# A change to a kernel

A Trainium2 kernel in raw Bass. Each change is traced through the code before it is run; then its result is given, and at the end why.

## The inputs

The reference program's inputs, by name, type and shape:

~~~text
L0_attn_hidden_states: float32 [4, 256, 256]
L0_attn_position_ids: int32 [4, 256]
L0_attn_q_w: float32 [256, 256]
L0_attn_k_w: float32 [256, 256]
L0_attn_v_w: float32 [256, 256]
L0_attn_o_w: float32 [256, 256]
L0_attn_W1: float32 [32, 8, 8]
L0_attn_b1: float32 [32, 1, 8]
L0_attn_ttt_norm_weight: float32 [32, 8]
L0_attn_ttt_norm_bias: float32 [32, 8]
L0_attn_ttt_lr_weight: float32 [32, 1, 256]
L0_attn_ttt_lr_bias: float32 [32, 1]
L0_attn_learnable_token_idx: float32 [16]
L0_attn_post_norm_weight: float32 [256]
L0_attn_post_norm_bias: float32 [256]
L0_ffn_router_gate: float32 [8, 256]
L0_ffn_expert_gate_up: float32 [8, 256, 256]
L0_ffn_expert_down: float32 [8, 128, 256]
~~~

## The kernel

This version passes the check below. Parts that the changes do not touch are left out, as marked.

~~~python
import concourse.bass as bass
from concourse import mybir
from contextlib import ExitStack
F32 = mybir.dt.float32
U32 = mybir.dt.uint32
ALU = mybir.AluOpType
ACT = mybir.ActivationFunctionType
AX = mybir.AxisListType
P = 128
B, L, HS = 4, 256, 256
NH, HD, K = 32, 8, 16
NG = 8
GT = L // NG
KC = HS // P
HH = P // HD
C1 = HD + 1
NE, NI = 8, 128
NF = 2 * B
NS = NF * NE // 2
SLOTS = [0, 3, 5, 5, 5, 5, 5, 4]
SMALL_WIDTHS = dict(ident=P, gam_row=HS, w0=C1 * HD, gam=HD, bet=HD, lrb=1, lti=K, inv=K, bet_row=HS, iota=NE, bmask=4,
                    cmask=4, mask_tok=GT, mask_last=GT, post_w=KC, post_b=KC, sel=P)
SMALL, SMALL_N = {}, 0
# ... lines 24 to 26 left out
EARLY_N = SMALL["bet_row"][0]
EPS, EPS_IN = 1e-6, 1e-5
F32R = mybir.dt.float32r
TOP = 0xFFFFF000
BR = P + 1
RT = NH + NE
def build(nc, x_bt_d, small_d, wkv_d, wq_d, wlrt_d, gup_d, down_d, wo_d, out_d):
    wblk_d = nc.dram_tensor("w_blocks", [B * KC * BR, P], F32, kind="Internal")
    share_d = nc.dram_tensor("shares", [NF * NE, P], F32, kind="Internal")
    with ExitStack() as ctx:
        def sb(name, shape, dt=F32):
            return ctx.enter_context(nc.sbuf_tensor(name, shape, dt))
        def sem(name):
            return ctx.enter_context(nc.semaphore(name))
        bank = [ctx.enter_context(nc.psum_tensor(f"bank{i}", [P, 512], F32)) for i in range(8)]
# ... lines 42 to 45 left out
        wo = sb("wo", [P, KC, HS])
# ... lines 47 to 51 left out
        def part(name):
            a, n = SMALL[name]
            return small[:, a:a + n]
# ... lines 55 to 85 left out
        xqm = sb("xqm", [P, 2, KC, B, 4, GT])
        KP = sb("KP", [P, 2, C1, GT])
        KT = sb("KT", [P, 2, GT, C1])
        QP = sb("QP", [P, 2, GT, HD])
# ... lines 90 to 95 left out
        T = sb("T", [P, 4, HD * K])
        XX = sb("XX", [P, K, HD + 1])
        S = sb("S", [P, 3, K])
# ... lines 99 to 103 left out
        W = bank[3][:, P:P + HD * C1]
# ... lines 105 to 110 left out
        A = sb("A", [P, 2, 4, KC * B * GT])
# ... lines 112 to 124 left out
        G = sb("G", [P, NF, HS])
        pe_warm = sb("pe_warm", [P, 256])
        warm = sb("warm", [P, 2 * NG + 2])
        xqb = sb("xqb", [P, 2, B, HS])
        zc = x_bt[:, :, :].rearrange("p (u b) c -> p u (b c)", u=2)
        yn = xn[:, :, :].rearrange("p (u b) c -> p u b c", u=2)
        biasr = xn[0:4, :, :].rearrange("p (u b) c -> p u (b c)", u=2)
        x_tok = xkT[:, :, :, :].rearrange("p k j t -> p (k j t)").rearrange("p (f c) -> p f c", c=HS)
        zsq = wkv[:, :, :, :].rearrange("p w k c -> p w (k c)")
        zg = sb("zg", [P, 2, 512])
        zv = sb("zv", [P, 2, 64])
        zs = zr = zv
        o = zg
        ostat = sb("ostat", [P, B, 6])
        omv = sb("omv", [P, B, 2])
        osd = sb("osd", [P, B])
        ors = sb("ors", [P, B])
        yT = xqm[:, :, :, :, :, :].rearrange("p u k j b t -> p u k j b t")
        def flat(a):
            return a.rearrange("p a b c -> p (a b c)") if len(a.shape) == 4 else a.rearrange("p a b -> p (a b)")
        sgpad_flat = sgpad[:, :, :, :, :].rearrange("p r h b d -> p (r h b d)")
        gup = (sgpad_flat, flat(G[:, :, :]))
        tops = (flat(x_bt[:, :, :]), flat(A[:, :, :, :]), xn_top)
        splits = [(gup[0], flat(gup_hi[:, 0]), flat(gup_lo[:, 0])), (gup[1], flat(gup_hi[:, 1]), flat(gup_lo[:, 1])),
                  (flat(xnT[:, :, :, :]), flat(xn_hi[:, :, :, :]), flat(xn_lo[:, :, :, :]))]
        names = """keys0 warm x_0 x_a x_b small small2 wkv wq wlrt gup0 gup1 down wo xt
            dve0 pool0 var std rin nmean xc xna xn0 xn xnT xnTc kch kchc qch qchc eta etaT sig wt
            pair0k pair0 pair0T rows rowsc xqb rmax onehot gap s12 wx tok kts
            zero_w zero_d top hi split queries pair pair_done targets sc scored mask masked chain vrc rstd sg w wrow w_saved w_loaded b_saved
            sgT sgp z0 z zc shareTp shareTc share_d share00 share01 share10 share11 gu gact gw h y g
            zg zv zs zr orow post0 osum ov os yn yTp yTa yTv o res fin out"""
        S_ = {n: sem("s_" + n) for n in names.split()}
        ROWS = slice(0, P)
        block = ctx.enter_context(nc.Block())
        def f_bank(f):
            return (2, 6, 4, 5, 3, 7, 0, 1)[f]
        def y_rows(f, k):
            if f < 4:
                return bank[2][:, 256 * (f % 2) + P * k:256 * (f % 2) + P * k + P]
            return bank[f_bank(f)][:, P * k:P * k + P]
        @block.sync
        def _(sp):
            sp.dma_start(x_bt[0:P // 2, 0, :], x_bt_d[0:P // 2, 0, :]).then_inc(S_["x_0"], 16)
            sp.dma_start(small[:, 0:EARLY_N], small_d[:, 0:EARLY_N]).then_inc(S_["small"], 16)
            sp.dma_start(x_bt[:, 1:4, :], x_bt_d[:, 1:4, :]).then_inc(S_["x_a"], 16)
            sp.dma_start(x_bt[:, 4:8, :], x_bt_d[:, 4:8, :]).then_inc(S_["x_b"], 16)
            sp.dma_start(wq[:, :, :], wq_d).then_inc(S_["wq"], 16)
            for k in range(KC):
                sp.dma_start(gup[k], gup_d[:, k]).then_inc(S_[f"gup{k}"], 16)
            sp.wait_ge(S_["zero_w"], 1)
            sp.dma_start(bass.AP(wblk_d, 0, [[P, P], [BR * P, B * KC], [1, P]]), wblk[:, 0, :, :]).then_inc(S_["zero_d"], 16)
            sp.dma_start(down[:, :, :], down_d).then_inc(S_["down"], 16)
            sp.dma_start(wo[:, :, :], wo_d).then_inc(S_["wo"], 16)
            sp.wait_ge(S_["zero_d"], 16)
            def save_w(j):
                sp.wait_ge(S_["wrow"], j + 1)
                if j:
                    sp.wait_ge(S_["w_loaded"], 16 * j)
                sp.dma_start(bass.AP(wblk_d, 0, [[HD * P + HD, P], [P, HD], [1, HD]]),
                             wrow[:, 0:HD * HD].rearrange("p (c d) -> p c d", d=HD)).then_inc(S_["w_saved"], 16)
            def load_w(j):
                sp.wait_ge(S_["w_saved"], 16 * (j + 1))
                if j >= 2:
                    sp.wait_ge(S_["z0"], j - 1)
                sp.dma_start(wblk[:, j % 2, :, :],
                             bass.AP(wblk_d, 0, [[P, P], [BR * P, B * KC], [1, P]])).then_inc(S_["w_loaded"], 16)
            def save_b(j):
                if j:
                    sp.wait_ge(S_["b_saved"], 64 * j)
                else:
                    sp.wait_ge(S_["xnT"], 5)
                for b in range(B):
                    sp.dma_start(biasr[j % 4:j % 4 + 1, j // 4, :].rearrange("p (h b d) -> p b h d", b=B, d=HD)[:, b],
                                 wrow[b * NH:b * NH + NH, HD * HD:]).then_inc(S_["b_saved"], 16)
            def load_shares(pair):
                if pair >= 2:
                    sp.wait_ge(S_["h"], 8 * (pair - 1))
                for half in range(2):
                    sp.dma_start(share[:, pair % 2, 4 * half:4 * half + 4, :],
                                 bass.AP(share_d, (4 * half * NF + 2 * pair) * P, [[0, P], [NF * P, 4], [1, 2 * P]])
                                 ).then_inc(S_[f"share{pair % 2}{half}"], 16)
# ... lines 206 to 208 left out
            for j in range(NG):
# ... lines 210 to 215 left out
                if j == 0:
                    sp.wait_ge(S_["shareTc"], 1)
                    sp.dma_start(bass.AP(share_d, 0, [[P, NF], [NF * P, NE], [1, P]]), shareT[:, :]).then_inc(S_["share_d"], 16)
                    sp.wait_ge(S_["share_d"], 16)
                    load_shares(0)
                    load_shares(1)
                if j in (2, 4):
                    load_shares(1 + j // 2)
                if j == 7:
                    sp.wait_ge(S_["sc"], 4 * NG)
                    sp.dma_start(x_tok[:, :, :], x_bt_d).then_inc(S_["xt"], 16)
            for f in range(0, NF, 2):
                sp.wait_ge(S_["fin"], f + 2)
                sp.dma_start(out_d[:, f:f + 2, :], G[:, f:f + 2, :]).then_inc(S_["out"], 16)
            sp.wait_ge(S_["out"], 16 * NF // 2)
        @block.gpsimd
        def _(pool):
            mask_bc = mask[:, :].unsqueeze(1).broadcast_to([P, KC * B, GT])
            def mask_scores(j, i):
                pool.wait_ge(S_["scored"], 4 * j + i)
                scores = A[:, j % 2, i - 1, :].rearrange("p (h t) -> p h t", t=GT)
                pool.tensor_tensor(scores, scores, mask_bc, ALU.mult).then_inc(S_["masked"], 1)
            pool.memset(pe_warm[:, :], 0.0).then_inc(S_["warm"], 1)
            pool.memset(KP[:, :, HD, :], 1.0).then_inc(S_["pool0"], 1)
            pool.memset(KT[:, :, :, HD], 1.0).then_inc(S_["pool0"], 1)
            pool.memset(wblk[:, 0, :, :], 0.0).then_inc(S_["zero_w"], 1)
            n = [2]
            def link(ins):
                n[0] += 1
                ins.then_inc(S_["pool0"], 1)
                pool.wait_ge(S_["pool0"], n[0])
            def centre(full, tree, m):
                v = full.rearrange("p (m d) -> p m d", d=HD)
                t4 = tree.rearrange("p (m d) -> p m d", d=4)
                link(pool.tensor_tensor(t4, v[:, :, 0:4], v[:, :, 4:8], ALU.add))
                link(pool.tensor_tensor(t4[:, :, 0:2], t4[:, :, 0:2], t4[:, :, 2:4], ALU.add))
                link(pool.tensor_tensor(t4[:, :, 0:1], t4[:, :, 0:1], t4[:, :, 1:2], ALU.add))
                link(pool.tensor_scalar(t4[:, :, 0:1], t4[:, :, 0:1], -1.0 / HD, 0.0, ALU.mult, ALU.add))
                return pool.tensor_tensor(v, v, t4[:, :, 0:1].broadcast_to([P, m, HD]), ALU.add)
            pool.wait_ge(S_["small"], 16)
            link(pool.tensor_tensor(gb[:, :], gam, bet, ALU.mult))
            link(centre(gb[:, :], gbtree[:, :], 1))
            def normalise_input(first, end, count):
                pool.wait_ge(S_["rin"], count)
                for j in range(first, end):
                    pool.tensor_scalar(xn[:, j, :], x_bt[:, j, :], mv[:, j, 0:1], rstd_in[:, j:j + 1],
                                       ALU.subtract, ALU.mult).then_inc(S_["xn"], 1)
            def bias_targets(j):
                pool.wait_ge(S_["pair_done"] if j else S_["pair0T"], j or 1)
                if j:
                    pool.tensor_copy(KT[:, j % 2, :, 0:HD], KP[:, j % 2, 0:HD, :].rearrange("p c t -> p t c")).then_inc(S_["kts"], 1)
                q = QP[:, j % 2, :, :]
                pool.tensor_tensor(q, q, gb[:, :].unsqueeze(1).broadcast_to([P, GT, HD]), ALU.add).then_inc(S_["targets"], 1)
            def masked_queries(j):
                pool.wait_ge(S_["qchc"], 2 + 2 * (j // 4))
                if j >= 2:
                    pool.wait_ge(S_["sc"], 4 * (j - 1))
                for h in range(4):
                    pool.tensor_scalar(xqm[:, j % 2, :, :, h, :], xqT[:, :, :, GT * j:GT * j + GT],
                                       cmask[:, h:h + 1], 0.0, ALU.mult, ALU.add).then_inc(S_["queries"], 1)
            def hidden_product(i):
                pair, e = divmod(i, NE)
                pool.wait_ge(S_["gact"], 2 * i + 1)
                if i:
                    pool.wait_ge(S_["h"], i)
                if i % 4 == 0:
                    pool.wait_ge(S_[f"share{pair % 2}{e // 4}"], 16 * (pair // 2 + 1))
                pool.tensor_tensor(gw[:, :], gate[:, i % 2, :], share[:, pair % 2, e, :], ALU.mult).then_inc(S_["gw"], 1)
                pool.wait_ge(S_["gw"], i + 1)
                pool.wait_ge(S_["gact"], 2 * i + 2)
                if i >= 2:
                    pool.wait_ge(S_["y"], i - 1)
                pool.tensor_tensor(hT[:, i % 2, :], gw[:, :], up[:, i % 2, :], ALU.mult).then_inc(S_["h"], 1)
            def half_scale(u):
                for k in range(2):
                    pool.wait_ge(S_["zc"], 4 * u + 4)
                    if u:
                        pool.wait_ge(S_["yn"], 2 * (k + 1))
                    pool.tensor_tensor(zg[:, k, :].rearrange("p (b c) -> p b c", c=HS),
                                       zc[:, u, 512 * k:512 * k + 512].rearrange("p (b c) -> p b c", c=HS),
                                       gam_row.unsqueeze(1).broadcast_to([P, 2, HS]), ALU.mult).then_inc(S_["zg"], 1)
            def pad_grads(j):
                pool.wait_ge(S_["sgT"], j + 1)
                if j >= 2:
                    pool.wait_ge(S_["z"], 2 * (j - 1))
                for hf in range(KC):
                    heads = slice(HH * hf, HH * hf + HH)
                    pool.tensor_tensor(sgpad[:, j % 2, heads, :, :],
                                       sgT[:, :].rearrange("p (h d) -> p h d", d=HD)[:, heads].unsqueeze(2)
                                       .broadcast_to([P, HH, B, HD]),
                                       bmask.unsqueeze(1).unsqueeze(3).broadcast_to([P, HH, B, HD]),
                                       ALU.mult).then_inc(S_["sgp"], 1)
            def residual(f):
                if f < 2:
                    pool.wait_ge(S_["osum"], f + 1)
                else:
                    pool.wait_ge(S_["yn"], 2 * B)
                pool.wait_ge(S_["res"], f + 1)
                pool.tensor_tensor(G[:, f, :], G[:, f, :], x_tok[:, f, :], ALU.add).then_inc(S_["fin"], 1)
            def lower_half(n):
                full, hi, lo = splits[n]
                pool.wait_ge(S_["hi"], n + 1)
                pool.tensor_tensor(lo.bitcast(F32R), full, hi, ALU.subtract).then_inc(S_["split"], 1)
            def lower_tiles(first, end):
                pool.wait_ge(S_["hi"], 3)
                pool.tensor_tensor(xn_lo[:, :, first:end, :].bitcast(F32R), xnT[:, :, first:end, :], xn_hi[:, :, first:end, :],
                                   ALU.subtract).then_inc(S_["split"], 1)
            def score_masks():
                pool.wait_ge(S_["tok"], 1)
                link(pool.tensor_scalar(mask2[:, :], mask_last, tok[:, K - 1:K], 0.0, ALU.mult, ALU.add))
                link(pool.tensor_tensor(mask[:, :].rearrange("p (m t) -> p m t", t=K),
                                        mask_tok.rearrange("p (m t) -> p m t", t=K),
                                        tok[:, :].unsqueeze(1).broadcast_to([P, 2, K]), ALU.mult))
                link(pool.tensor_tensor(mask[:, :], mask[:, :], mask2[:, :], ALU.add))
            def routes():
                pool.wait_ge(S_["rmax"], 1)
                pool.tensor_tensor(gap[:, :], mx[:, :, 0], mx[:, :, 1], ALU.subtract).then_inc(S_["gap"], 1)
            def route_weights():
                pool.wait_ge(S_["onehot"], 2)
                pool.wait_ge(S_["s12"], 2)
                for k in range(2):
                    link(pool.tensor_tensor(oh[:, k, :, :], oh[:, k, :, :],
                                            s12[:, k, :].unsqueeze(2).broadcast_to([P, NF, NE]), ALU.mult))
                pool.tensor_tensor(wexp[:, :, :], oh[:, 0, :, :], oh[:, 1, :, :], ALU.add).then_inc(S_["wx"], 1)
# ... lines 340 to 355 left out
            def query_bias(n):
                pool.wait_ge(S_["rowsc"], 4)
                for i in range(n, n + 2):
                    rows = xqb[:, i // B, i % B, :]
                    pool.tensor_tensor(rows, rows, bet_row, ALU.add).then_inc(S_["xqb"], 1)
            def first_half_rows():
                for k in range(2):
                    pool.wait_ge(S_["zr"], k + 1)
                    pool.wait_ge(S_["zg"], k + 1)
                    rows = o[:, k, :].rearrange("p (a d) -> p a d", d=HD)
                    link(pool.tensor_tensor(rows, rows, zr[:, k, :].unsqueeze(2).broadcast_to([P, 64, HD]), ALU.mult))
                    pool.wait_ge(S_["xqb"], 2 * B)
                    pool.tensor_tensor(o[:, k, :], o[:, k, :],
                                       xqb[:, 0, 2 * k:2 * k + 2, :].rearrange("p b c -> p (b c)"), ALU.add).then_inc(S_["orow"], 1)
            slot = 0
            for j in range(1, NG):
# ... lines 372 to 376 left out
                else:
                    pad_grads(j - 1)
                    hidden_product(slots.pop(0))
                mask_scores(j, 1)
                if 1 < j < NG - 1:
                    bias_targets(j + 1)
                if j > 1:
                    mask_scores(j, 2)
                    hidden_product(slots.pop(0))
                else:
                    hidden_product(slots.pop(0))
                    mask_scores(j, 2)
                if j == 6:
                    first_half_rows()
                mask_scores(j, 3)
                hidden_product(slots.pop(0))
                mask_scores(j, 4)
                if j + 1 < NG:
                    masked_queries(j + 1)
                if 1 < j < 6:
                    query_bias(2 * (j - 2))
                if j == 5:
                    half_scale(0)
                for i in slots:
                    hidden_product(i)
            pad_grads(NG - 1)
            half_scale(1)
            pool.wait_ge(S_["xt"], 16)
            for f in range(NF):
                residual(f)
        @block.scalar
        def _(act):
            act.dma_start(x_bt[P // 2:P, 0, :], x_bt_d[P // 2:P, 0, :]).then_inc(S_["x_0"], 16)
            act.dma_start(wkv[:, :, :, :], wkv_d).then_inc(S_["wkv"], 16)
            act.dma_start(wlrt[:, :, :], wlrt_d).then_inc(S_["wlrt"], 16)
            act.dma_start(small[:, EARLY_N:], small_d[:, EARLY_N:]).then_inc(S_["small2"], 16)
            def input_std(n, first, end):
                act.wait_ge(S_["var"], n + 1)
                if n == 0:
                    act.wait_ge(S_["dve0"], 4)
                act.activation(std_in[:, first:end], mv[:, first:end, 1], ACT.Sqrt,
                               bias=eps_in[:, 0:1]).then_inc(S_["std"], 1)
            def normalise_early():
                act.wait_ge(S_["nmean"], 1)
                for j in range(1, 4):
                    act.activation(xn[:, j, :], x_bt[:, j, :], ACT.Identity, bias=nmean[:, j - 1:j]).then_inc(S_["xc"], 1)
                act.wait_ge(S_["rin"], 2)
                for j in range(1, 4):
                    act.wait_ge(S_["xc"], j)
                    act.activation(xn[:, j, :], xn[:, j, :], ACT.Copy, scale=rstd_in[:, j:j + 1]).then_inc(S_["xna"], 1)
            def xn_out0():
                act.wait_ge(S_["xnT"], 1)
                act.copy(xnT[:, :, 0, :], bank[4][:, 0:KC * P].rearrange("p (k t) -> p k t", k=KC)).then_inc(S_["xnTc"], 1)
            def xn_out(banks, count, first, end):
                for k in range(KC):
                    act.wait_ge(S_["xnT"], count + k)
                    act.copy(xnT[:, k, first:end, :].rearrange("p j t -> p (j t)"),
                             bank[banks[k]][:, 0:P * (end - first)]).then_inc(S_["xnTc"], 1)
            def keys_out(n, banks, first, end):
                for hf in range(KC):
                    act.wait_ge(S_["kch"], 2 * n + hf + 1)
                    act.copy(xkT[:, hf, first:end, :].rearrange("p j t -> p (j t)"),
                             bank[banks[hf]][:, P * (first % 4):P * (first % 4) + P * (end - first)]).then_inc(S_["kchc"], 1)
            def queries_out(u):
                for hf in range(KC):
                    act.wait_ge(S_["qch"], 2 * u + hf + 1)
                    act.copy(xqT[:, hf, :, P * u:P * u + P].rearrange("p b (j t) -> p j b t", t=GT),
                             bank[hf][:, :].rearrange("p (j b t) -> p j b t", j=4, b=B)).then_inc(S_["qchc"], 1)
            def rates(n, first, end):
                act.wait_ge(S_["etaT"], n + 1)
                if n == 0:
                    act.wait_ge(S_["small"], 16)
                act.activation(sig[:, GT * first:GT * end], eta[:, GT * first:GT * end], ACT.Sigmoid,
                               bias=lrb).then_inc(S_["sig"], 1)
            def query_rows(u):
                for i in range(2 * u, 2 * u + 2):
                    act.wait_ge(S_["rows"], i + 1)
                    act.copy(xqb[:, u, :, P * (i % 2):P * (i % 2) + P],
                             bank[4 + 2 * (i % 2)][:, :].rearrange("p (b c) -> p b c", b=B)).then_inc(S_["rowsc"], 1)
            def high_half(n):
                act.wait_ge(S_["top"], n + 1)
                act.copy(splits[n][1].bitcast(F32R), tops[n]).then_inc(S_["hi"], 1)
            def scores_out(j, i):
                act.wait_ge(S_["sc"], 4 * j + i)
                act.activation(A[:, j % 2, i - 1, :], bank[2][:, 0:256], ACT.Identity,
                               bias=one[:, 0:1]).then_inc(S_["scored"], 1)
            def step_std(n):
                act.wait_ge(S_["vrc"], n + 1)
                act.activation(sv[:, :], sxx[:, :], ACT.Sqrt, scale=1.0 / HD).then_inc(S_["rstd"], 1)
            def expert_slot(i):
                if i >= 10 and i % NE == 2:
                    output_rows(i // NE - 1)
                if i < NS:
                    bk = bank[4 + i % 2]
                    act.wait_ge(S_["gu"], i + 1)
                    if i >= 2:
                        act.wait_ge(S_["h"], i - 1)
                    act.activation(gate[:, i % 2, :], bk[:, 0:2 * P], ACT.Silu).then_inc(S_["gact"], 1)
                    act.activation(up[:, i % 2, :], bk[:, 2 * P:4 * P], ACT.Copy).then_inc(S_["gact"], 1)
            def output_rows(pair):
                act.wait_ge(S_["y"], NE * (pair + 1))
                act.activation(G[:, 2 * pair:2 * pair + 2, :].rearrange("p f c -> p (f c)"), bank[7][:, :], ACT.Silu).then_inc(S_["g"], 1)
            def preload_sqrt(n):
                act.activation(warm[:, n:n + 1], eps[:, :], ACT.Sqrt)
            def half_out(u):
                if u:
                    act.wait_ge(S_["zv"], 2)
                views = (zsq.rearrange("p w (k h d) -> p (w k) h d", k=2, d=HD),
                         x_bt[:, 4 * u:4 * u + 4, :].rearrange("p b (h d) -> p b h d", d=HD))
                for view, func in zip(views, (ACT.Square, ACT.Copy)):
                    for k in range(2):
                        if func == ACT.Square:
                            act.wait_ge(S_["z"], 8 * u + 6 + k + 1)
                        act.activation(view[:, :, HH * k:HH * k + HH, :].rearrange("p b h d -> p h b d"),
                                       bank[k][:, :].rearrange("p (h b d) -> p h b d", b=B, d=HD), func
                                       ).then_inc(S_["zc"], 1)
            def norm_z(u):
                for k in range(2):
                    act.wait_ge(S_["zv"], 2 * u + k + 1)
                    act.activation(zs[:, k, :], zv[:, k, :], ACT.Sqrt, bias=eps[:, 0:1], scale=1.0 / HD).then_inc(S_["zs"], 1)
            def norm_o(u):
                for k in range(2):
                    act.wait_ge(S_["ov"], 2 * u + k + 1)
                    act.activation(osd[:, 2 * k:2 * k + 2], omv[:, 2 * k:2 * k + 2, 1], ACT.Sqrt,
                                   bias=eps[:, 0:1]).then_inc(S_["os"], 1)
            def post_rows(f):
                act.wait_ge(S_["yTp"], f + 1)
                for k in range(KC):
                    act.activation(yT[:, f // B, k, :, f % B, :],
                                   y_rows(f, k).rearrange("p (j t) -> p j t", t=GT), ACT.Identity,
                                   scale=post_w[:, k:k + 1], bias=post_b[:, k:k + 1]).then_inc(S_["yTa"], 1)
            input_std(0, 0, 1)
            xn_out0()
            rates(0, 0, 1)
            preload_sqrt(0)
            input_std(1, 1, 4)
# ... lines 513 to 532 left out
            act.wait_ge(S_["shareTp"], 1)
            act.copy(shareT[:, :], bank[5][0:NF * NE, 0:P]).then_inc(S_["shareTc"], 1)
            act.wait_ge(S_["hi"], 2)
            scores_out(0, 1)
# ... lines 537 to 569 left out
                    step_std(2 * j + 2)
                if j == 4:
                    scores_out(j, 4)
                for i in slots:
                    expert_slot(i)
            act.wait_ge(S_["small2"], 16)
            preload_sqrt(0)
            half_out(1)
            norm_z(1)
            output_rows(3)
            preload_sqrt(0)
            norm_o(1)
            post_rows(4)
            post_rows(5)
        @block.vector
        def _(v):
            n0 = [0]
            def link(ins, semaphore=S_["dve0"], count=n0):
                count[0] += 1
                ins.then_inc(semaphore, 1)
                v.wait_ge(semaphore, count[0])
            link(v.memset(eps_in[:, :], EPS_IN))
            link(v.memset(eps[:, :], EPS))
            link(v.memset(one[:, :], 1.0))
            link(v.memset(XX[:, :, HD:], HD * EPS))
            def input_stats(sem_name, first, end):
                v.wait_ge(S_[sem_name], 16 if first else 32)
                for j in range(first, end):
                    ins = v.bn_stats(stats[:, j, :], x_bt[:, j, :])
                link(ins)
                for j in range(first, end):
                    ins = v.bn_aggr(mv[:, j, :], stats[:, j, :])
                ins.then_inc(S_["var"], 1)
            def input_rstd(n, first, end):
                v.wait_ge(S_["std"], n + 1)
                v.reciprocal(rstd_in[:, first:end], std_in[:, first:end]).then_inc(S_["rin"], 1)
# ... lines 606 to 625 left out
            def token_rates():
                link(v.tensor_tensor(tok[:, :], inv, lti, ALU.add))
                link(v.tensor_scalar(tok[:, :], tok[:, :], 0.0, None, ALU.max))
                v.tensor_scalar(ntok[:, :], tok[:, K - 1:K], -1.0, None, ALU.mult).then_inc(S_["tok"], 1)
                v.wait_ge(S_["tok"], 1)
            rows_out = bank[7][:, 0:NG * RT].rearrange("p (j e) -> p j e", e=RT)
            def rates_to_pairs(n, first, end):
                v.wait_ge(S_["eta"], n + 1)
                v.transpose(eta[:, GT * first:GT * end].rearrange("p (j t) -> p j t", t=GT),
                            rows_out[:, first:end, 0:NH]).then_inc(S_["etaT"], 1)
            def keys_by_token(ring, rows):
                return v.transpose(KT[:, ring, :, 0:HD].rearrange("p t c -> p c t"), rows.rearrange("p (h c) -> p c h", c=HD))
            def keys_by_channel(ring, rows):
                return v.transpose(KP[:, ring, 0:HD, :], rows.rearrange("p (h c) -> p c h", c=HD))
            def targets_by_token(ring, rows):
                return v.transpose(QP[:, ring, :, :].rearrange("p t c -> p c t"), rows.rearrange("p (h c) -> p c h", c=HD))
            def group_to_pairs(ring, bk):
                keys_by_channel(ring, bk[:, 0:256])
                return targets_by_token(ring, bk[:, 256:512])
            def route_choices():
# ... lines 646 to 658 left out
                for k in range(2):
                    v.tensor_tensor(oh[:, k, :, :], iota.unsqueeze(1).broadcast_to([P, NF, NE]),
                                    mif[:, :, k:k + 1].broadcast_to([P, NF, NE]), ALU.is_equal).then_inc(S_["onehot"], 1)
            OPS = 18
            def minibatch(j, ring, m, fill, last=False):
# ... lines 664 to 702 left out
                done(6)
                v.tensor_reduce(sxx[:, :], XX[:, :, :], AX.X, ALU.add).then_inc(S_["vrc"], 1)
                done(7)
                v.tensor_reduce(S[:, :, :], T[:, 1:4, :].rearrange("p k (t d) -> p k t d", d=HD), AX.X,
# ... lines 707 to 717 left out
                done(11)
                v.tensor_reduce(S[:, 1, :], rs[:, :, :].rearrange("p k t -> p t k"), AX.X, ALU.add).then_inc(chain, 1)
                done(12)
                v.tensor_tensor(aq, q, b3(rr[:, 0, :]), ALU.mult).then_inc(chain, 1)
# ... lines 722 to 749 left out
            def upper_half(n):
                if n < 2:
                    v.wait_ge(S_[f"gup{n}"], 16)
                else:
                    v.wait_ge(S_["xnTc"], 5)
                if n == 0:
                    v.wait_ge(S_["xna"], 3)
                    v.wait_ge(S_["xn"], 4)
                full = splits[n][0]
                v.tensor_scalar(tops[n].bitcast(U32), full.bitcast(U32), TOP, None, ALU.bitwise_and).then_inc(S_["top"], 1)
            def group(j, ring, fills=lambda m, i: None, last=False):
                def next_pairs(i):
                    if i == 0 and not last:
                        v.wait_ge(S_["pair"], j + 1)
                        first = isinstance(j, int) and j == 1
                        group_to_pairs(1 - ring, bank[5 if first else 6]).then_inc(S_["pair_done"], 1)
                    fills(0, i)
                minibatch(j, ring, 0, next_pairs)
                minibatch(j, ring, 1, lambda i: fills(1, i), last)
                gradients_out(j)
            def gradients_out(j):
                if not isinstance(j, int) or j:
                    v.wait_ge(S_["sgp"], 2 * j)
                v.transpose(sgT[:, :].rearrange("p (h d) -> p d h", d=HD),
                            sgb[:, :, :].rearrange("p d t -> p (d t)")).then_inc(S_["sgT"], 1)
            def half_variance(u):
                for k in range(2):
                    v.wait_ge(S_["zc"], 4 * u + 2)
                    v.tensor_reduce(zv[:, k, :], zsq[:, k, :].rearrange("p (a d) -> p a d", d=HD), AX.X,
                                    ALU.add).then_inc(S_["zv"], 1)
            def first_half_factors():
                for k in range(2):
                    v.wait_ge(S_["zs"], k + 1)
                    v.reciprocal(zr[:, k, :], zs[:, k, :]).then_inc(S_["zr"], 1)
            def row_stats(k):
                for b in range(2):
                    ins = v.bn_stats(ostat[:, 2 * k + b, :], o[:, k, HS * b:HS * b + HS])
                link(ins, S_["post0"], post_count)
                for b in range(2):
                    ins = v.bn_aggr(omv[:, 2 * k + b, :], ostat[:, 2 * k + b, :])
                ins.then_inc(S_["ov"], 1)
            def first_half_stats():
                for k in range(2):
                    v.wait_ge(S_["orow"], k + 1)
                    row_stats(k)
            def second_half_rows(k):
                p0 = post_count
                v.wait_ge(S_["zs"], 3 + k)
                link(v.reciprocal(zr[:, k, :], zs[:, k, :]), S_["post0"], p0)
                v.wait_ge(S_["zg"], 3 + k)
                link(v.tensor_tensor(o[:, k, :].rearrange("p (a d) -> p a d", d=HD),
                                     zg[:, k, :].rearrange("p (a d) -> p a d", d=HD),
                                     zr[:, k, :].unsqueeze(2).broadcast_to([P, 64, HD]), ALU.mult), S_["post0"], p0)
                v.tensor_tensor(o[:, k, :], o[:, k, :],
                                xqb[:, 1, 2 * k:2 * k + 2, :].rearrange("p b c -> p (b c)"), ALU.add).then_inc(S_["osum"], 1)
                v.wait_ge(S_["osum"], k + 1)
                row_stats(k)
            def post_rows(f):
                v.wait_ge(S_["yTp"], f + 1 if f >= 4 else f // 2 * 2 + 2)
                for k in range(KC):
                    v.tensor_scalar(yT[:, f // B, k, :, f % B, :],
                                    y_rows(f, k).rearrange("p (j t) -> p j t", t=GT),
                                    post_w[:, k:k + 1], post_b[:, k:k + 1], ALU.mult, ALU.add).then_inc(S_["yTv"], 1)
            def half_normalise(u, k):
                v.wait_ge(S_["os"], 2 * u + k + 1)
                link(v.reciprocal(ors[:, 2 * k:2 * k + 2], osd[:, 2 * k:2 * k + 2]), S_["post0"], post_count)
                for b in range(2):
                    i = 2 * k + b
                    v.tensor_scalar(yn[:, u, i, :], o[:, k, HS * b:HS * b + HS], omv[:, i, 0:1], ors[:, i:i + 1],
                                    ALU.subtract, ALU.mult).then_inc(S_["yn"], 1)
            def gate_rows(first, end):
                for f in range(first, end):
                    v.wait_ge(S_["o"], f + 1)
                    v.wait_ge(S_["g"], f // 2 + 1)
                    v.tensor_tensor(G[:, f, :], bank[f_bank(f)][:, 256:512], G[:, f, :], ALU.mult).then_inc(S_["res"], 1)
            post_count = [0]
            def first_fills(i):
                if i == 0:
                    input_stats("x_a", 1, 4)
                    v.wait_ge(S_["var"], 2)
                    v.tensor_scalar(nmean[:, :], mv[:, 1:4, 0], -1.0, None, ALU.mult).then_inc(S_["nmean"], 1)
                    v.wait_ge(S_["pair0"], 1)
                    targets_by_token(0, bank[5][:, 0:256]).then_inc(S_["pair0T"], 1)
                    keys_by_channel(0, bank[6][:, 0:256])
                    input_rstd(1, 1, 4)
                elif i == 1:
                    token_rates()
                    input_stats("x_b", 4, 8)
                    v.wait_ge(S_["sig"], 1)
                elif i == 3:
                    input_rstd(2, 4, 8)
            def second_fills(i):
                if i == 0:
                    v.wait_ge(S_["pair"], 1)
                    group_to_pairs(1, bank[6]).then_inc(S_["pair_done"], 1)
                elif i == 1:
                    upper_half(0)
                    upper_half(1)
                    upper_half(2)
                elif i == 2:
                    rates_to_pairs(1, 1, NG)
# ... lines 851 to 858 left out
            def routes_and_rates(m, i):
                if (m, i) == (0, 0):
                    route_choices()
                if (m, i) == (0, 1):
                    v.wait_ge(S_["sig"], 2)
# ... lines 864 to 867 left out
            def first_half_a(m, i):
                if (m, i) == (0, 1):
                    half_variance(0)
                if (m, i) == (1, 1):
                    first_half_factors()
            def first_half_b(m, i):
                if (m, i) == (0, 1):
                    first_half_stats()
                if (m, i) == (1, 1):
                    half_normalise(0, 0)
                    half_normalise(0, 1)
            group(6, 0, first_half_a)
            group(7, 1, first_half_b, last=True)
            v.wait_ge(S_["small2"], 16)
            post_rows(0)
            post_rows(1)
            half_variance(1)
            post_rows(2)
            post_rows(3)
            second_half_rows(0)
            gate_rows(0, 2)
            second_half_rows(1)
            half_normalise(1, 0)
            half_normalise(1, 1)
            gate_rows(2, 4)
            post_rows(6)
            post_rows(7)
            gate_rows(4, NF)
        @block.tensor
        def _(pe):
            pe.wait_ge(S_["warm"], 1)
            for _ in range(7):
                pe.matmul(bank[2][:, 0:256], pe_warm[:, 0:P], pe_warm[:, :], start=True, stop=True)
            pe.wait_ge(S_["small"], 16)
            def xn_channels(banks, first, end):
                for k in range(KC):
                    for j in range(first, end):
                        pe.wait_ge(S_["xna"] if j < 4 else S_["xn"], j if j < 4 else j - 3)
                        ins = pe.transpose(bank[banks[k]][:, P * (j - first):P * (j - first) + P], xn[:, j, P * k:P * k + P], ident)
                    ins.then_inc(S_["xnT"], 1)
            def channels(w, banks, u, name, first=0, end=4):
                for hf in range(KC):
                    for k in range(KC):
                        ins = pe.matmul(bank[banks[hf]][:, P * first:P * end], w[:, k, P * hf:P * hf + P],
                                        xnT[:, k, 4 * u + first:4 * u + end, :].rearrange("p j t -> p (j t)"),
                                        start=(k == 0), stop=(k == KC - 1))
                    ins.then_inc(S_[name], 1)
            def rates(first, end):
                for j in range(first, end):
                    for k in range(KC):
                        ins = pe.matmul(bank[7][:, RT * j:RT * j + RT], xnT[:, k, j, :], wlrt[:, k, :],
                                        start=(k == 0), stop=(k == KC - 1))
                ins.then_inc(S_["eta"], 1)
            def pair_rows(j, bk):
                for hf in range(KC):
                    pe.transpose(bk[:, P * hf:P * hf + P], xkT[:, hf, j, :], ident)
                return target_rows(j, bk[:, 256:512])
            def target_rows(j, rows):
                for k in range(KC):
                    ins = pe.matmul(rows, xnT[:, k, j, :], wt[:, k, :], start=(k == 0), stop=(k == KC - 1))
                return ins
            def key_rows(j, rows):
                for k in range(KC):
                    ins = pe.matmul(rows, xnT[:, k, j, :], wk[:, k, :], start=(k == 0), stop=(k == KC - 1))
                return ins
            def next_pair_rows(j):
                pe.wait_ge(S_["pair_done"], j - 1)
                pair_rows(j, bank[6]).then_inc(S_["pair"], 1)
# ... lines 936 to 949 left out
            def query_rows(u):
                pe.wait_ge(S_["qchc"], 2 * (u + 1))
                if u:
                    pe.wait_ge(S_["rowsc"], 2)
                else:
                    pe.wait_ge(S_["xnTc"], 5)
                    pe.wait_ge(S_["pair_done"], 1)
                for hf in range(KC):
                    for b in range(B):
                        ins = pe.transpose(bank[4 + 2 * hf][:, P * b:P * b + P], xqT[:, hf, b, P * u:P * u + P], ident)
                    ins.then_inc(S_["rows"], 1)
            def share_rows():
                pe.wait_ge(S_["wx"], 1)
                pe.wait_ge(S_["pair_done"], 2)
                pe.transpose(bank[5][0:NF * NE, 0:P], wexp[:, :, :].rearrange("p f e -> p (f e)"), ident).then_inc(S_["shareTp"], 1)
            def expert_slot(i):
                if i < NS:
# ... lines 967 to 995 left out
            def group_start(j):
# ... lines 997 to 999 left out
                if j == 4:
                    pe.wait_ge(S_["zc"], 4)
                rows_j = slice(32 * (j % 4), 32 * (j % 4) + 32)
                for hf in range(KC):
# ... lines 1004 to 1008 left out
            def group_end(j):
                pe.wait_ge(S_["masked"], 4 * (j + 1))
                rows_j = slice(32 * (j % 4), 32 * (j % 4) + 32)
                for h in range(NH):
# ... lines 1013 to 1016 left out
                    ins = pe.matmul(bank[hf][rows_j, 4 * HD * r:4 * HD * r + 4 * HD], A[:, j % 2, q, c:c + GT],
                                    sgpad[:, j % 2, h, :, :].rearrange("p b d -> p (b d)"),
                                    start=False, stop=(j % 4 == 3 and r == HH - 1), skip_group_check=True)
                    if r == HH - 1:
                        ins.then_inc(S_["z"], 1)
            def half_bias(u):
                pe.wait_ge(S_["small2"], 16)
                pe.wait_ge(S_["b_saved"], 256 * (u + 1))
                for k in range(2):
                    pe.matmul(bank[k][:, :], sel, biasr[:, u, 512 * k:512 * k + 512],
                              start=False, stop=False, skip_group_check=True)
            def post_channels(f):
                pe.wait_ge(S_["yn"], f + 1)
                if f == 0:
                    pe.wait_ge(S_["scored"], 4 * NG)
                if f == 2:
                    pe.wait_ge(S_["yTv"], 4)
                if f == 4:
                    pe.wait_ge(S_["sgT"], NG)
                if f == 5:
                    pe.wait_ge(S_["g"], NF // 2)
                for k in range(KC):
                    ins = pe.transpose(y_rows(f, k), yn[:, f // 4, f % 4, P * k:P * k + P], ident)
                ins.then_inc(S_["yTp"], 1)
            def project(f):
                if f < B:
                    pe.wait_ge(S_["yTv"], 8)
                else:
                    pe.wait_ge(S_["yTa"], 4)
                    pe.wait_ge(S_["yTv"], 12)
                for k in range(KC):
                    ins = pe.matmul(bank[f_bank(f)][:, 256:512], yT[:, f // B, k, f % B].rearrange("p b t -> p (b t)"), wo[:, k, :],
                                    start=(k == 0), stop=(k == KC - 1))
                ins.then_inc(S_["o"], 1)
            pe.wait_ge(S_["xn0"], 1)
            for k in range(KC):
                ins = pe.transpose(bank[4][:, P * k:P * k + P], xn[:, 0, P * k:P * k + P], ident)
            ins.then_inc(S_["xnT"], 1)
            pe.wait_ge(S_["wkv"], 16)
            pe.wait_ge(S_["xnTc"], 1)
            key_rows(0, bank[6][:, 0:256]).then_inc(S_["pair0k"], 1)
# ... lines 1058 to 1114 left out
            group_end(NG - 1)
            post_channels(2)
            post_channels(3)
            expert_slot(NS)
            expert_slot(NS + 1)
            pe.wait_ge(S_["wo"], 16)
            pe.wait_ge(S_["gact"], 2 * NS)
            for f in range(4):
                project(f)
            def zero_products(count):
                for _ in range(count):
                    pe.matmul(bank[1][:, 0:256], pe_warm[:, 0:P], pe_warm[:, :], start=True, stop=True)
            pe.wait_ge(S_["zc"], 8)
            pe.wait_ge(S_["ov"], 3)
            zero_products(4)
            pe.wait_ge(S_["ov"], 4)
            zero_products(1)
            for f in range(4, NF):
                post_channels(f)
            for f in range(4, NF):
                project(f)
def kernel(**inputs):
    import numpy as np
    import concourse.bacc as bacc
    from concourse.bass_utils import run_bass_kernel_spmd
    a = {k: np.ascontiguousarray(w) for k, w in inputs.items()}
    def in_major(w):
        return w.T.reshape(KC, P, -1).transpose(1, 0, 2)
    def rep(w):
        return np.broadcast_to(w.reshape(1, -1), (P, w.size))
    def pairs(w):
        return np.broadcast_to(w.reshape(1, NH, -1), (B, NH, w.size // NH)).reshape(P, -1)
    x = a["L0_attn_hidden_states"]
    gu = a["L0_ffn_expert_gate_up"].reshape(NE, KC, P, NI, 2).transpose(2, 1, 0, 4, 3).reshape(P, KC, NE, 2 * NI)
    p = np.arange(P)
    s, t = p[:, None] % GT, np.arange(GT)[None, :]
    parts = {
        "gam": pairs(a["L0_attn_ttt_norm_weight"]), "bet": pairs(a["L0_attn_ttt_norm_bias"]),
        "w0": np.concatenate([pairs(a["L0_attn_W1"]), pairs(a["L0_attn_b1"])], 1),
        "lrb": pairs(a["L0_attn_ttt_lr_bias"]),
        "gam_row": rep(a["L0_attn_ttt_norm_weight"]), "bet_row": rep(a["L0_attn_ttt_norm_bias"]),
        "lti": rep(a["L0_attn_learnable_token_idx"]), "inv": rep(1.0 / np.arange(1, K + 1)),
        "iota": rep(np.arange(NE)), "bmask": p[:, None] // GT == np.arange(4)[None, :],
        "cmask": p[:, None] // HD % 4 == np.arange(4)[None, :],
        "mask_tok": ((s // K == t // K) & (s <= t)) * -1.0, "mask_last": (s // K < t // K) * -1.0,
        "post_w": a["L0_attn_post_norm_weight"].reshape(KC, P).T,
        "post_b": a["L0_attn_post_norm_bias"].reshape(KC, P).T,
        "ident": np.eye(P), "sel": p[:, None] == p[None, :] // GT,
    }
    arrays = {
        "x_bt": x.reshape(B, NG, GT, HS).transpose(0, 2, 1, 3).reshape(P, NG, HS),
        "small": np.concatenate([np.asarray(parts[k], np.float32) for k in SMALL], 1),
        "wkv": np.stack([in_major(a["L0_attn_k_w"]), in_major(a["L0_attn_v_w"])], 1),
        "wq": in_major(a["L0_attn_q_w"]),
        "wlrt": np.concatenate([in_major(a["L0_attn_ttt_lr_weight"].reshape(NH, HS)), in_major(a["L0_ffn_router_gate"])], 2),
        "gup": gu.reshape(P, KC, NE * 2 * NI), "down": a["L0_ffn_expert_down"].transpose(1, 0, 2), "wo": in_major(a["L0_attn_o_w"]),
    }
    arrays = {f"in_{k}": np.ascontiguousarray(w, dtype=np.float32) for k, w in arrays.items()}
    nc = bacc.Bacc("TRN2", target_bir_lowering=False, num_devices=1)
    aps = [nc.dram_tensor(k, w.shape, F32, kind="ExternalInput").ap() for k, w in arrays.items()]
    out = nc.dram_tensor("out", (P, NF, HS), F32, kind="ExternalOutput").ap()
    build(nc, *aps, out)
    r = run_bass_kernel_spmd(nc, [arrays], core_ids=[0])
    return r.results[0]["out"].reshape(B, GT, NG, HS).transpose(0, 2, 1, 3).reshape(B, L, HS)
~~~

## The check

Each version is built for the chip and then run in the instruction-level simulator with its race detector on. The run must end, and the outputs must be finite and agree with the reference within bounds. A version can fail by a data race, a semaphore race, a deadlock, NaN or inf, wrong values, a read of memory that it has not written, or a refusal by the build. The simulator fills memory that was never written with NaN and refuses most reads of bytes that still belong to an earlier tile. The race detector takes semaphore waits and drains, with what follows from them, as order. Queue order serves between TensorE's matmuls and transposes, except in the row-tile case below; on another engine it does not order a compute instruction's write after an earlier compute instruction's read, whatever the distance. It also counts as data races, when nothing orders them, two engines on one PSUM bank and 32-partition quadrant, reads included; two matmuls from different row tiles of one tiling mode into one bank and quadrant; and two Pool instructions in which different Q7 cores both read or both write the same 16 partitions, the cores being counted from each operand's start partition. A wait on an engine's compute instruction covers its earlier compute instructions. Most reads of SBUF or PSUM bytes last written under another tensor's name are refused, padding included.

## Change 1, to the kernel above

~~~diff
--- before.py
+++ after.py
@@ -152,7 +152,7 @@
             pair0k pair0 pair0T rows rowsc xqb rmax onehot gap s12 wx tok kts
             zero_w zero_d top hi split queries pair pair_done targets sc scored mask masked chain vrc rstd sg w wrow w_saved w_loaded b_saved
             sgT sgp z0 z zc shareTp shareTc share_d share00 share01 share10 share11 gu gact gw h y g
-            zg zv zs zr orow post0 osum ov os yn yTp yTa yTv o res fin out"""
+            zg zv zs zr orow post0 osum ov os yn yTp yTa yTv o res fin fin_last out"""
         S_ = {n: sem("s_" + n) for n in names.split()}
         ROWS = slice(0, P)
         block = ctx.enter_context(nc.Block())
@@ -162,6 +162,8 @@
             if f < 4:
                 return bank[2][:, 256 * (f % 2) + P * k:256 * (f % 2) + P * k + P]
             return bank[f_bank(f)][:, P * k:P * k + P]
+        def o_rows(f):
+            return bank[6][:, 256 * f:256 * f + 256] if f < 2 else bank[f_bank(f)][:, 256:512]
         @block.sync
         def _(sp):
             sp.dma_start(x_bt[0:P // 2, 0, :], x_bt_d[0:P // 2, 0, :]).then_inc(S_["x_0"], 16)
@@ -224,10 +226,14 @@
                 if j == 7:
                     sp.wait_ge(S_["sc"], 4 * NG)
                     sp.dma_start(x_tok[:, :, :], x_bt_d).then_inc(S_["xt"], 16)
-            for f in range(0, NF, 2):
+            for f in range(0, NF - 2, 2):
                 sp.wait_ge(S_["fin"], f + 2)
                 sp.dma_start(out_d[:, f:f + 2, :], G[:, f:f + 2, :]).then_inc(S_["out"], 16)
-            sp.wait_ge(S_["out"], 16 * NF // 2)
+            sp.wait_ge(S_["fin"], NF - 1)
+            sp.dma_start(out_d[:, NF - 2, :], G[:, NF - 2, :]).then_inc(S_["out"], 16)
+            sp.wait_ge(S_["fin_last"], 1)
+            sp.dma_start(out_d[:, NF - 1, :], G[:, NF - 1, :]).then_inc(S_["out"], 16)
+            sp.wait_ge(S_["out"], 16 * (NF // 2 + 1))
         @block.gpsimd
         def _(pool):
             mask_bc = mask[:, :].unsqueeze(1).broadcast_to([P, KC * B, GT])
@@ -397,12 +403,13 @@
                     query_bias(2 * (j - 2))
                 if j == 5:
                     half_scale(0)
+                if j == NG - 1:
+                    pad_grads(NG - 1)
                 for i in slots:
                     hidden_product(i)
-            pad_grads(NG - 1)
             half_scale(1)
             pool.wait_ge(S_["xt"], 16)
-            for f in range(NF):
+            for f in range(NF - 1):
                 residual(f)
         @block.scalar
         def _(act):
@@ -492,7 +499,7 @@
                                        ).then_inc(S_["zc"], 1)
             def norm_z(u):
                 for k in range(2):
-                    act.wait_ge(S_["zv"], 2 * u + k + 1)
+                    act.wait_ge(S_["zv"], 2 * u + 2)
                     act.activation(zs[:, k, :], zv[:, k, :], ACT.Sqrt, bias=eps[:, 0:1], scale=1.0 / HD).then_inc(S_["zs"], 1)
             def norm_o(u):
                 for k in range(2):
@@ -500,7 +507,7 @@
                     act.activation(osd[:, 2 * k:2 * k + 2], omv[:, 2 * k:2 * k + 2, 1], ACT.Sqrt,
                                    bias=eps[:, 0:1]).then_inc(S_["os"], 1)
             def post_rows(f):
-                act.wait_ge(S_["yTp"], f + 1)
+                act.wait_ge(S_["yTp"], f + 1 if f >= 4 else 4)
                 for k in range(KC):
                     act.activation(yT[:, f // B, k, :, f % B, :],
                                    y_rows(f, k).rearrange("p (j t) -> p j t", t=GT), ACT.Identity,
@@ -576,6 +583,8 @@
             preload_sqrt(0)
             half_out(1)
             norm_z(1)
+            post_rows(2)
+            post_rows(3)
             output_rows(3)
             preload_sqrt(0)
             norm_o(1)
@@ -773,9 +782,11 @@
                 v.transpose(sgT[:, :].rearrange("p (h d) -> p d h", d=HD),
                             sgb[:, :, :].rearrange("p d t -> p (d t)")).then_inc(S_["sgT"], 1)
             def half_variance(u):
+                sums = zv[:, :, :].rearrange("p w (k h) -> p (w k) h", k=2)
+                squares = zsq.rearrange("p w (k h d) -> p (w k) h d", k=2, d=HD)
                 for k in range(2):
-                    v.wait_ge(S_["zc"], 4 * u + 2)
-                    v.tensor_reduce(zv[:, k, :], zsq[:, k, :].rearrange("p (a d) -> p a d", d=HD), AX.X,
+                    v.wait_ge(S_["zc"], 4 * u + k + 1)
+                    v.tensor_reduce(sums[:, :, HH * k:HH * k + HH], squares[:, :, HH * k:HH * k + HH, :], AX.X,
                                     ALU.add).then_inc(S_["zv"], 1)
             def first_half_factors():
                 for k in range(2):
@@ -819,9 +830,9 @@
                                     ALU.subtract, ALU.mult).then_inc(S_["yn"], 1)
             def gate_rows(first, end):
                 for f in range(first, end):
-                    v.wait_ge(S_["o"], f + 1)
+                    v.wait_ge(S_["o"], max(f + 1, 2))
                     v.wait_ge(S_["g"], f // 2 + 1)
-                    v.tensor_tensor(G[:, f, :], bank[f_bank(f)][:, 256:512], G[:, f, :], ALU.mult).then_inc(S_["res"], 1)
+                    v.tensor_tensor(G[:, f, :], o_rows(f), G[:, f, :], ALU.mult).then_inc(S_["res"], 1)
             post_count = [0]
             def first_fills(i):
                 if i == 0:
@@ -882,17 +893,16 @@
             post_rows(0)
             post_rows(1)
             half_variance(1)
-            post_rows(2)
-            post_rows(3)
             second_half_rows(0)
-            gate_rows(0, 2)
             second_half_rows(1)
             half_normalise(1, 0)
             half_normalise(1, 1)
-            gate_rows(2, 4)
             post_rows(6)
             post_rows(7)
-            gate_rows(4, NF)
+            gate_rows(0, NF)
+            v.wait_ge(S_["xt"], 16)
+            v.wait_ge(S_["res"], NF)
+            v.tensor_tensor(G[:, NF - 1, :], G[:, NF - 1, :], x_tok[:, NF - 1, :], ALU.add).then_inc(S_["fin_last"], 1)
         @block.tensor
         def _(pe):
             pe.wait_ge(S_["warm"], 1)
@@ -1039,13 +1049,12 @@
                     ins = pe.transpose(y_rows(f, k), yn[:, f // 4, f % 4, P * k:P * k + P], ident)
                 ins.then_inc(S_["yTp"], 1)
             def project(f):
-                if f < B:
-                    pe.wait_ge(S_["yTv"], 8)
-                else:
-                    pe.wait_ge(S_["yTa"], 4)
-                    pe.wait_ge(S_["yTv"], 12)
+                if f in (0, 6):
+                    pe.wait_ge(S_["yTv"], 4 if f < B else 8)
+                if f in (2, 4):
+                    pe.wait_ge(S_["yTa"], 4 if f < B else 8)
                 for k in range(KC):
-                    ins = pe.matmul(bank[f_bank(f)][:, 256:512], yT[:, f // B, k, f % B].rearrange("p b t -> p (b t)"), wo[:, k, :],
+                    ins = pe.matmul(o_rows(f), yT[:, f // B, k, f % B].rearrange("p b t -> p (b t)"), wo[:, k, :],
                                     start=(k == 0), stop=(k == KC - 1))
                 ins.then_inc(S_["o"], 1)
             pe.wait_ge(S_["xn0"], 1)
@@ -1121,9 +1130,9 @@
             pe.wait_ge(S_["gact"], 2 * NS)
             for f in range(4):
                 project(f)
-            def zero_products(count):
+            def zero_products(count, bk=1):
                 for _ in range(count):
-                    pe.matmul(bank[1][:, 0:256], pe_warm[:, 0:P], pe_warm[:, :], start=True, stop=True)
+                    pe.matmul(bank[bk][:, 0:256], pe_warm[:, 0:P], pe_warm[:, :], start=True, stop=True)
             pe.wait_ge(S_["zc"], 8)
             pe.wait_ge(S_["ov"], 3)
             zero_products(4)
@@ -1131,6 +1140,7 @@
             zero_products(1)
             for f in range(4, NF):
                 post_channels(f)
+            zero_products(2, 2)
             for f in range(4, NF):
                 project(f)
 def kernel(**inputs):
~~~

### Trace

1. Hunks in order.
 - Names: new semaphore `fin_last`.
 - `o_rows(f)`: f = 0, 1 go to bank 6 columns 0:256 and 256:512; the rest keep `f_bank(f)` columns 256:512.
 - SP: three pair stores, then rows 6 and 7 singly; final `out` wait.
 - Pool: `pad_grads(7)` moves ahead of the leftover slots at j = 7; `residual` stops at f = 6.
 - ACT: `norm_z` waits for both `zv` counts; `post_rows(2)` and `post_rows(3)` arrive from DVE with a `yTp` wait of 4.
 - DVE: `half_variance` splits by heads; `gate_rows` uses `o_rows` and `max(f + 1, 2)`; the tail is reordered; row 7's residual is added.
 - PE: `project` has new waits and output; `zero_products(2, 2)` writes bank 2 columns 0:256.

2. Output stores. The loop runs f = 0, 2, 4 with `fin` at 2, 4, 6. Row 6 waits for `fin` 7, which pool's `residual(0..6)` reaches exactly. Row 7 waits for `fin_last` 1. Five stores of 16 give 80, and `16 * (NF // 2 + 1)` is 80. Each slice is [128, 256] on both sides, so counts and shapes agree.

3. Is row 7 safe on DVE? Before `v.tensor_tensor(G[:, NF - 1, :], ...)` stand `v.wait_ge(S_["xt"], 16)` and `v.wait_ge(S_["res"], NF)`. The eighth `res` is on the product that writes G row 7, so this same-engine read-after-write has the semaphore that the Trainium skill's VectorE page demands. `x_tok` was filled by the `xt` DMA as a view of `xkT`. Both SBUF inputs start at partition 0. Pool's `residual` touches only rows 0 to 6.

4. Does moving `pad_grads(7)` close a cycle? `SLOTS[7]` is 4, so j = 7 owns slots 28 to 31. The printed branch consumes 28, 29 and 30 around the masks; only `hidden_product(31)` falls behind `pad_grads(7)`. That call waits for `sgT` 8 and `z` 12. `sgT` 8 comes at the end of DVE group 7, whose `gradients_out(7)` needs `sgp` 14, supplied by `pad_grads(6)` earlier in the same pool trip. All four mask calls are issued before the move.
 Could ACT or PE need `h` 32 before that? ACT's `expert_slot(31)` waits for `h` 30, which is slot 29. PE's last drains, `expert_slot(NS)` and `expert_slot(NS + 1)`, stand after `group_end(7)`. Parts of the PE `expert_slot` and the ACT loop are left out; nothing printed asks for `h` 32 before `sgT` 8. The chain ends without a loop.

5. `half_variance` shapes. `zsq` is [P, 2, 512]; `squares` becomes [P, 4, 32, 8]. `zv` [P, 2, 64] becomes `sums` [P, 4, 32], where w steps 64 and k steps 32, so (w k) merges at step 32. For k = 0 the reduce reads [P, 4, 16, 8] and writes [P, 4, 16]; for k = 1 heads 16:32. All 128 sums land in the old positions.
 Is its wait early? `half_out` squares bank k into `view[:, :, HH * k:HH * k + HH, :]`, all four rows of that head half. With u = 1, counts 5 and 6 are those squares, and the waits are 5 and 6. While DVE reads heads 0:16, ACT may write heads 16:32: separate bytes.

6. Users of `zv`. Each reduce now touches both w rows, so one count would no longer suffice for `zs[:, 0, :]`; `act.wait_ge(S_["zv"], 2 * u + 2)` demands both, values 2 and 4. For the overwrite at u = 1, pool's reads of `zr` end before the `orow` additions, and DVE has waited for `orow` 2 in `first_half_stats`. `half_out(1)` rewrites `zsq` only after `zv` 2. The in-place reciprocal of `zr[:, 0, :]` waits for `zs` 3, behind `zv` 4.

7. Bank 2. DVE reads f = 0, 1 after `yTp` 2; `post_channels(2)` waits for `yTv` 4 before rewriting the bank. ACT reads f = 2, 3 after `yTp` 4, when both transposes are complete. Does `zero_products(2, 2)` then collide with ACT? Earlier on PE, `project(2)` waited for `yTa` 4, four increments from ACT's rows 2 and 3. No `o_rows` lies in bank 2 now, so the zeros overwrite nothing wanted.

8. Bank 6. The last printed readers are DVE's `group_to_pairs` and, earlier, ACT's `query_rows`. `project(0)` waits for `yTv` 4, behind all of DVE's groups, and `gact` 64 stands before it. Rows f = 0 and 1 share the bank: `start` of f = 1 clears bits, not data, by the Trainium skill's PSUM page, and group 0 has finished. DVE's read of f = 0 while PE writes f = 1 would be a bank conflict; `max(f + 1, 2)` makes DVE wait for both. Row 2 needs `o` 3 in bank 4, row 3 `o` 4 in bank 5.

9. `project` counts. DVE gives `yTv` 4 from rows 0, 1 and 8 from rows 6, 7. ACT gives `yTa` 4 from rows 2, 3 and 8 from 4, 5. The waits at f = 0, 2, 4, 6 are `yTv` 4, `yTa` 4, `yTa` 8, `yTv` 8. They cover both the `yT` data and the readers of banks 3, 7, 0 and 1 whose other halves are then written. ACT's new writes into `xqm` ring 0 follow `yTp` 4, behind PE's score reads. `post_w` has been covered by ACT's `small2` wait.

10. Tail deadlock walk. ACT finishes `half_out(1)` after `z` 16, and `norm_z(1)` needs DVE's `half_variance(1)`, which comes after rows 0 and 1 only. Then ACT rows 2, 3 need `yTp` 4, issued by PE before its projections. `output_rows(3)` needs `y` 32, also already issued. DVE's `half_normalise(1, 0)` needs `os` 3, which follows `ov` 3 from `second_half_rows(0)`. PE's channels 4 to 7 need `yn` 5 to 8 and `g` 4. DVE's rows 6, 7 need `yTp` 8, and its gates come last, so no PE wait before `project(7)` depends on `o` or `res`.

11. Same-engine order on DVE after the removals. `second_half_rows(0)` reuses `omv` and `ostat` read or written in the first half; its `post0` waits stand between. `half_normalise(1, k)` reads `omv` only after `os`, which follows `ov`. The gates removed from between carried no wait that these lines need.

12. Weighing. The riskiest new access is row 0 in bank 6 beside row 1's matmuls, closed by `max(f + 1, 2)`; next is the bank 2 zero product, closed by `yTa` 4 in `project(2)`. The hidden ACT and PE loop lines leave a small doubt about the moved `pad_grads(7)`. The forecast is a pass.

Verdict before the run: it passes the check (chance of passing: 88 in 100).

### Result

The version failed with a data race.

~~~text
RaceCondition: Single-core race (core 0)
WRITE(xqm) without proper synchronization with prior op READ(xqm) which is PE instruction #1141, but this WRITE is only synchronized with PE instructions through #1136.
Prior Instruction I-3447 :  PE Matmult wait:S[s_yTv]>=4 out=[dt.float32@bank6_set:[[512, 128], [1, 256]]] in=[dt.float32@wo_set:[[512, 128], [1, 256]], dt.float32@xqm_set:[[2048, 128], [1, 128]]] start_tensor_calc=True stop_tensor_calc=False tile_size=(128, 128) tile_position=(0, 0) 
Current Instruction I-1017 : ACT Activation wait:S[s_yTp]>=4 out=[dt.float32@xqm_set+64:[[2048, 128], [128, 4], [1, 32]]] in=[dt.float32@bank2_set:[[512, 128], [1, 128]], dt.float32@small_set+843:[[973, 128], [1, 1]], dt.float32@small_set+841:[[973, 128], [1, 1]], 0] func=ActivationFunctionType.Identity  update:S[s_yTa]++1
~~~

## Trying a fix

The message pairs PE's read of `xqm` at offset 0, 128 contiguous elements, after `yTv` 4 into bank 6 (`project(0)`, k = 0) with ACT's write at offset 64: four runs of 32, 128 apart, which is `post_rows(2)`, k = 0. `post_rows(f)` fills `yT[:, f // B, k, :, f % B, :]`, a slice of every 128-block; `project(f)` reads the whole block `yT[:, f // B, k, f % B]`. Each projection thus needs all four rows of its half. Step 9's claim that the waits cover the `yT` data is false: the changed `project` waits only for `yTv` 4 at f = 0. Likewise, f = 4 and 5 wait for `yTa` 8 but not for rows 6 and 7 (`yTv` 8). Both counts belong before the first projection of each half, so the waits in `project` are the place; ACT and DVE keep their rows.

~~~diff
--- before.py
+++ after.py
@@ -1050,7 +1050,6 @@
                 ins.then_inc(S_["yTp"], 1)
             def project(f):
-                if f in (0, 6):
+                if f in (0, 4):
                     pe.wait_ge(S_["yTv"], 4 if f < B else 8)
-                if f in (2, 4):
                     pe.wait_ge(S_["yTa"], 4 if f < B else 8)
                 for k in range(KC):
~~~

Every read of a `yT` half now follows its eight writes: `yTv` 4 and `yTa` 4, then 8 and 8. The earlier waits risk a cycle, but ACT's rows 2 and 3 need only `yTp` 4, `zv` 4 and `z` 16, all reachable before `project(0)`; rows 4 to 7 need `yTp` up to 8, issued before `project(4)`. DVE's gates follow its rows. Bank readers stay covered. A second fault in left-out lines remains possible, so a pass is likely. Chance of passing: 90 in 100.

The patched version passed the check.

The pass bears out the cause: with both counts ahead of `project(0)` and `project(4)`, the writers are ordered before the reads. The patch cures the fault; it gives up only the overlap of projections with the rows they read. The patched version was not run on a chip. The forecast's "need only `yTp` 4, `zv` 4 and `z` 16" is false: ACT also waits for `small2` 16 before `half_out(1)`.

## Why change 1 failed

The deciding rule comes from the check: order between two engines comes from semaphore waits and drains, with what follows from them. The Trainium skill's overview also says that engines are unsynchronized without semaphores. Before the change `yTv` 8 stood ahead of every f < 4, and `yTa` 4 with `yTv` 12 ahead of the rest, so each half was complete. A chip could be harmed: `project(0)` could multiply old contents of ring 0 of `xqm`, earlier written by `masked_queries`.

The trace in hindsight. Step 9 went wrong. It says of the new waits, "They cover both the `yT` data and the readers of banks 3, 7, 0 and 1". The bank half holds; the `yT` half assumed that `project(f)` reads only what `post_rows(f)` wrote. The printed indices show otherwise: `f % B` sits in the fifth place of the write and the fourth of the read. The old waits hinted at it, since they asked for all the rows of a half before its first projection.

The same step checks ACT's writes into ring 0 against the score reads, never against `project(0)` and `project(1)`. It also missed the second instance, at `project(4)` and `project(5)`, which the patched version covers too.

Step 12 then ranked bank 6 and bank 2 as riskiest and passed over `yT`. Apart from the fault, step 2's "Each slice is [128, 256] on both sides" holds only for the single stores of rows 6 and 7: the three pair stores move [128, 2, 256], and their two sides agree as well.

To carry over. When a consumer's wait is thinned, or producers of its buffer move to another engine, expand the index of the write and of the read separately, and list every producer whose bytes one read covers; a shared loop variable does not make them the same slice.
